# A change to a kernel

A Trainium2 kernel in raw Bass. Each change is traced through the code before it is run; then its result is given, and at the end why.

## The inputs

From the reference program:

~~~python
kernel_name = 'mk_seq_preln_d1_jaxref_r4_e4cb5b'
~~~

The reference program's inputs, by name, type and shape:

~~~text
L0_attn_x: float32 [8, 1024, 256]
L0_attn_ln1_g: float32 [256]
L0_attn_ln1_b: float32 [256]
L0_attn_ln2_g: float32 [256]
L0_attn_ln2_b: float32 [256]
L0_attn_Wr: float32 [256, 256]
L0_attn_Ww: float32 [256, 256]
L0_attn_Wk: float32 [256, 256]
L0_attn_Wv: float32 [256, 256]
L0_attn_Wo: float32 [256, 256]
L0_attn_time_decay: float32 [256]
L0_attn_time_first: float32 [256]
L0_attn_Wkey: float32 [1024, 256]
L0_attn_Wval: float32 [256, 1024]
L0_attn_Wrec: float32 [256, 256]
L0_ffn_expert_sel: float32 [32, 256]
L0_ffn_keys: float32 [32, 256, 128]
L0_ffn_values: float32 [32, 128, 256]
~~~

## The kernel

This version passes the check below. Parts that the changes do not touch are left out, as marked.

~~~python
from contextlib import ExitStack
import numpy as np
import concourse.bass as bass
from concourse import mybir
F32 = mybir.dt.float32
F32R = mybir.dt.float32r
BF16 = mybir.dt.bfloat16
U32 = mybir.dt.uint32
I32 = mybir.dt.int32
ALU = mybir.AluOpType
ACT = mybir.ActivationFunctionType
AX_X = mybir.AxisListType.X
P = 128
LN_EPS = 1e-5
WKV_EPS = 1e-8
B, S, D, F = 8, 1024, 256, 1024
E, DE, TOPK = 32, 128, 4
# ... lines 18 to 21 left out
KD = D // P
KF = F // P
assert S == 2 * TILE and D == 256
ROW = D + TOPK
BLOCK = 256
SUB = BLOCK // P
# ... lines 28 to 33 left out
RING = 8
UNIT = P
EARLY = ((N - TILE) * TOPK - E * (UNIT - 1)) // UNIT // (SUB * RING) * RING
UNITS = -(-((N * TOPK - E) // UNIT + E) // (SUB * RING)) * SUB * RING
NSTEPS = UNITS // SUB
NBLOCKS = UNITS
OUT_ROWS = N * TOPK
W = KD * DE + D
# ... lines 42 to 46 left out
HEAD = SUB * RING
assert FILL_SP == FILLS * FILL_RINGS and HEAD <= EARLY * SUB
LIST_ENDS, PLANNED = 1, 2
LATE_Y = RING // 2 * SUB * D
EXPERT_WORDS = RING * SUB * D + RING // 2 * SUB * (2 * KD * DE + ROW + 2 * KD * P + 2 * P) + SUB * TOPK + RING * SUB
# ... lines 52 to 58 left out
def after(eng, sem, count):
    if isinstance(count, int) and count <= 0:
        return
    eng.wait_ge(sem, count)
def program(nc, x, w_time, w_out, w_rec, w_key, w_val, ln_params, decay_in, sel_in, expert_in,
            consts_in, out, lists, expert_rows, residual):
    with ExitStack() as whole:
# ... lines 66 to 78 left out
        HALF = E * W * 4
# ... lines 80 to 82 left out
        values_hi = nc.alloc_sbuf_tensor_at("values_hi", [P, E, D], F32R, offset=arena_at + HALF - E * D * 4)
        experts_lo = nc.alloc_sbuf_tensor_at("experts_lo", [P, E, W], F32R, offset=arena_at + HALF)
# ... lines 85 to 89 left out
        plan_expert = keep("plan_expert", [P, UNITS], I32)
# ... lines 91 to 103 left out
        sent = [sem(f"sent_{r}") for r in range(RING)]
        y_done = sem("y_done")
        with ExitStack() as experts:
            running = expert_phase(nc, experts, sem, locals())
# ... lines 108 to 134 left out
def load_resid(eng, resid, residual, loaded, n):
    groups = slice(n * RESID_PIECE, (n + 1) * RESID_PIECE)
    eng.dma_start(resid[:, groups, :], residual[n * RESID_PIECE * P:(n + 1) * RESID_PIECE * P, :]
                  .rearrange("(g p) d -> p g d", p=P)).then_inc(loaded, 16)
def mix_phase(nc, mix, sem, g):
# ... lines 140 to 144 left out
    values_hi, experts_lo, experts_raw = g["values_hi"], g["experts_lo"], g["experts_raw"]
    plan_ready, resid, resid_loaded = g["plan_ready"], g["resid"], g["resid_loaded"]
    plan_read = g["plan_read"]
    plan_expert, plan_row, plan_mark, fill_row = (g[n] for n in ("plan_expert", "plan_row", "plan_mark",
# ... lines 149 to 257 left out
    ps = mix.enter_context(nc.psum_tensor("ps", [P, 8, 512], F32))
    TR, PR, VAL, MISC = 0, 2, 4, 6
# ... lines 260 to 286 left out
    def settled_on(eng, s, count):
        if isinstance(count, int):
            eng.wait_ge(s, count)
        else:
            with eng.register() as value:
                eng.reg_mov(value, count)
                eng.wait_ge(setup_v, 1)
                eng.wait_ge(s, value)
    def landed(eng, sems, p, pair, back, each=1):
        after(eng, sems[(p - back) % 2], 16 * each * (pair + (p - back) // 2 + 1))
# ... lines 297 to 310 left out
    def part(n):
        return slice(n * PART, (n + 1) * PART)
    def on_sync(sp):
# ... lines 314 to 323 left out
        def step(t, p, pair):
            has_t, has_u, has_v, has_next, _ = stages(t)
            if has_next:
                after(sp, xx_ready, t)
                sp.dma_start(x_sb[:, 1 - p], x[bass.ds((t + 1) * TILE, TILE), :]
                             .rearrange("(j p) d -> p j d", p=P)).then_inc(x_loaded[1 - p], 16)
            if has_v:
                after(sp, x1_ready, t - 1)
                sp.dma_start(residual[bass.ds((t - 2) * TILE, TILE), :]
# ... lines 333 to 346 left out
    def on_tensor(pe):
        def transposes(dst, src, k, ready):
            for j in range(J):
                mm = pe.transpose(ps[:, dst + k, j * P:(j + 1) * P], src[:, j, k * P:(k + 1) * P], ident)
            mm.then_inc(ready, 1)
        def passes(bank, w_parts, x_parts, n_k, ready):
# ... lines 353 to 355 left out
            for k in range(n_k):
                for w, m in ((w_hi, x_hi), (w_hi, x_lo), (w_lo, x_hi)):
                    mm = pe.matmul(bank, w(k), m(k), start=n == 0, stop=n == last)
                    n += 1
            mm.then_inc(ready, 1)
        def t1(tile, q):
            after(pe, xn1_ready, tile + 1)
            after(pe, xn2t_ready, 2 * tile - 2)
            after(pe, eg_exp, tile - 2)
            for k in range(KD):
                transposes(TR, xn1[:, q], k, t1_ready)
        def step(t, p, pair):
# ... lines 368 to 370 left out
            def second_transposes():
                if has_u:
                    for j in range(J):
                        pe.wait_ge(xn2_ready, J * U + j + 1)
                        for k in range(KD):
                            mm = pe.transpose(ps[:, TR + k, j * P:(j + 1) * P], xn2[:, j, k * P:(k + 1) * P], ident)
                            if j == J - 1:
                                mm.then_inc(t2_ready, 1)
            def branch_transposes():
                if has_v:
# ... lines 381 to 383 left out
                    for j in range(J):
                        for m in range(KD):
                            at = (j % 2) * D + m * P
                            mm = pe.transpose(ps[:, MISC + j // 2, at:at + P], th_c[:, m, j * P:(j + 1) * P], ident)
                    mm.then_inc(cmt_ready, 1)
            if isinstance(t, int) and t == 0:
                pe.wait_ge(loaded["ln"], 16)
                pe.wait_ge(loaded["t"], 16)
                for m in range(8):
# ... lines 393 to 395 left out
                    for k in range(KD):
                        mm = pe.matmul(ps[:, MISC, m:m + 1], raw_t[:, m // 2, k, (m % 2) * P:(m % 2 + 1) * P],
                                       ln[:, 1, k:k + 1], start=k == 0, stop=k == KD - 1)
                mm.then_inc(bias_done, 1)
                pe.wait_ge(split_lo, 1)
            if has_t:
                for m in range(8):
                    if m == 0:
                        after(pe, xn1t_ready, 2 * t + 2)
                        after(pe, kr_ready, KF * (t - 1) - 1)
                        after(pe, rank_used, t - 2)
                    elif m == 1:
                        after(pe, kr_ready, KF * (t - 1))
# ... lines 409 to 416 left out
                    c = slice((m % 2) * P, (m % 2 + 1) * P)
# ... lines 418 to 423 left out
            if isinstance(t, int) and t == 0:
# ... lines 425 to 430 left out
                for m in range(KD):
                    for k in range(KD):
                        mm = pe.matmul(ps[:, MISC + 1, D + KF + m:D + KF + m + 1],
                                       raw_r[:, k, m * P:(m + 1) * P], ln[:, 3, k:k + 1],
                                       start=k == 0, stop=k == KD - 1)
                mm.then_inc(bias_done, 1)
            def key(m):
# ... lines 438 to 441 left out
                if m < 2:
                    if has_t:
                        pe.wait_ge(ku_ready, 2 * t + m + 1)
                    elif m == 0:
                        after(pe, kr_ready, KF * U - 1)
                        pe.wait_ge(rank_used, V)
                    else:
                        after(pe, kr_ready, KF * U)
# ... lines 450 to 457 left out
            if has_v:
                after(pe, x3_ready, V + 1)
# ... lines 460 to 465 left out
            if has_u:
# ... lines 467 to 469 left out
                after(pe, x1_ready, U)
                for m in range(KD):
                    c = slice(m * P, (m + 1) * P)
                    passes(ps[:, MISC + m, :], (lambda k: wr_hi[:, k, c], lambda k: wr_lo[:, k, c]),
                           (lambda k: xn2t_hi[:, k, :], lambda k: xn2t_lo[:, k, :]), KD, rec_ready)
            if has_v:
# ... lines 476 to 480 left out
                for j in range(J):
                    for k in range(KD):
                        mm = pe.matmul(ps[:, TR, j * E:(j + 1) * E], x3t[:, k, j * P:(j + 1) * P],
                                       sel[:, k, :], start=k == 0, stop=k == KD - 1)
                mm.then_inc(logits_ready, 1)
            if has_next:
                t1(t + 1, 1 - p)
            def ranks():
# ... lines 489 to 493 left out
                for j in range(J + 1):
                    cols = ps[:, PR, j * E:(j + 1) * E]
                    for i in range(j):
                        mm = pe.matmul(cols, ones_bf[:], mask[:, i, :], start=i == 0,
                                       stop=j == J and i == j - 1)
                    if j < J:
                        mm = pe.matmul(cols, tri_bf[:], mask[:, j, :], start=j == 0, stop=True)
                mm.then_inc(rank_ready, 1)
            def outputs():
# ... lines 503 to 507 left out
                for j in range(J):
                    bank = ps[:, MISC + j // 2, (j % 2) * D:(j % 2 + 1) * D]
                    c = slice(j * P, (j + 1) * P)
                    for k in range(KD):
                        pe.matmul(bank, y_hi[:, k, c], wo_hi[:, k, :], start=k == 0, stop=False)
                        pe.matmul(bank, y_hi[:, k, c], wo_lo[:, k, :], start=False, stop=False)
                        mm = pe.matmul(bank, y_lo[:, k, c], wo_hi[:, k, :], start=False, stop=k == KD - 1)
                mm.then_inc(o_ready, 1)
            if has_u:
# ... lines 517 to 522 left out
                for f in range(KF):
# ... lines 524 to 528 left out
                    for m in range(KD):
                        bank = ps[:, VAL + m, :]
                        c = slice(m * P, (m + 1) * P)
# ... lines 532 to 536 left out
                    for m in range(KD):
                        mm = pe.matmul(ps[:, VAL + m, :], wv_hi[:, f, m * P:(m + 1) * P], k_lo[:, f, :],
                                       start=False, stop=f == KF - 1, skip_group_check=True)
                mm.then_inc(val_ready, 1)
# ... lines 541 to 545 left out
    def plan_sums(pe):
        pe.wait_ge(plan_counts, 1)
        for n, lhs in enumerate((ones_bf[0:PARTS, :], spread[:, 0, :])):
# ... lines 549 to 552 left out
    def on_scalar(act):
        def hi1(tile):
            for k in range(KD):
                act.wait_ge(t1_ready, 2 * tile + k + 1)
                act.activation(xn1t_hi[:, k, :], ps[:, TR + k, :], ACT.Copy).then_inc(hi1_ready, 1)
# ... lines 558 to 563 left out
        def step(t, p, pair):
# ... lines 565 to 567 left out
            if isinstance(t, int) and t == 0:
# ... lines 569 to 580 left out
                act.activation(wo_hi[:], raw_o[:], ACT.Copy).then_inc(split_hi, 1)
# ... lines 582 to 591 left out
            if has_u:
# ... lines 593 to 596 left out
                for k in range(KD):
                    act.wait_ge(t2_ready, 2 * U + k + 1)
                    act.activation(xn2t_hi[:, k, :], ps[:, TR + k, :], ACT.Copy).then_inc(hi2_ready, 1)
# ... lines 600 to 611 left out
            def square(m):
                if has_u:
                    act.wait_ge(kr_ready, KF * U + m + 1)
                    after(act, klo_ready, KF * U + m + 1 - KRING)
                    act.activation(ksq[:, m % KRING, :], kr[:, m % KRING, :], ACT.Square).then_inc(ksq_ready, 1)
                    act.activation(k_hi[:, m, :], kr[:, m % KRING, :], ACT.Square).then_inc(khi_ready, 1)
            def exponentials():
                if has_v:
                    act.wait_ge(logits_ready, V + 1)
                    after(act, mask_ready, V)
# ... lines 622 to 644 left out
            if has_v:
                for k in range(KD):
                    act.wait_ge(t3_ready, 2 * V + k + 1)
                    act.activation(x3t[:, k, :], ps[:, VAL + k, :], ACT.Copy).then_inc(x3t_ready, 1)
# ... lines 649 to 651 left out
            if has_next:
                after(act, xp_ready, t)
# ... lines 654 to 669 left out
            if has_t:
                for m in range(KD):
                    act.wait_ge(yprod_ready, 2 * t + m + 1)
                    act.activation(y_hi[:, m, :], th_r[:, m, :], ACT.Copy).then_inc(yhi_ready, 1)
            square(6)
            square(7)
            if isinstance(t, int) and t == 0:
                for n, (hi, raw) in enumerate(((wk_hi, raw_k), (wr_hi, raw_r), (wv_hi, raw_v))):
                    act.wait_ge(folded, n + 1)
                    act.activation(hi[:], raw[:], ACT.Copy).then_inc(split_hi, 1)
        def round_experts(first, end):
            act.wait_ge(val_ready, NT)
            for n in range(first, end):
                act.wait_ge(experts_loaded[n], 16)
                act.activation(values_hi[:, part(n), :], experts_raw[:, part(n), KD * DE:],
                               ACT.Copy).then_inc(experts_rounded, 1)
# ... lines 686 to 689 left out
    def on_vector(dve):
        def settled(s, n):
            settled_on(dve, s, n)
        def ln_stats(n, src, tile):
            after(dve, rs_ready[n], tile)
# ... lines 695 to 711 left out
        def split_experts(first, end):
            for n in range(first, end):
                dve.wait_ge(experts_rounded, n + 1)
                dve.tensor_tensor(experts_lo[:, part(n), KD * DE:], experts_raw[:, part(n), KD * DE:],
                                  values_hi[:, part(n), :].bitcast(F32),
# ... lines 717 to 723 left out
        def step(t, p, pair):
# ... lines 725 to 771 left out
            if has_u:
                dve.wait_ge(o_ready, U + 1)
                landed(dve, x1_stored, p, pair, 3)
                after(dve, x3_ready, U - 1)
# ... lines 776 to 877 left out
        def route(t, p, pair, V):
# ... lines 879 to 890 left out
            dve.tensor_copy(gates[:, bass.ds(V * J, J), :], top8[:, :, 0:TOPK])
# ... lines 892 to 899 left out
            after(dve, placed_ready, V)
# ... lines 901 to 978 left out
        def plan_head():
# ... lines 980 to 987 left out
            dve.tensor_copy(plan_expert[:, 0:HEAD], slot_f[:])
# ... lines 989 to 995 left out
        def plan_begin(dve):
# ... lines 997 to 1005 left out
            for c, row in enumerate((units_upto, offset, full_late)):
# ... lines 1007 to 1021 left out
        def plan_experts(dve):
            dve.wait_ge(plan_read, 1)
            dve.tensor_scalar(plan_mark[:, HEAD:UNITS], pe_[:], 1.0, float(SPACED), ALU.add, ALU.mult)
            dve.tensor_scalar(plan_expert[:, HEAD:UNITS], pe_[:], float(E - 1), None, ALU.min)
# ... lines 1026 to 1037 left out
    def on_gpsimd(pool):
        def ln_scale(n, tile):
            settled_on(pool, mv_ready[n], tile + 1)
# ... lines 1041 to 1050 left out
        def ln0_scale(tile, q):
            s = ln_step[0]
            settled_on(pool, mv_ready[0], tile + 1)
# ... lines 1054 to 1061 left out
            settled_on(pool, s, L0 * tile + 4)
# ... lines 1063 to 1065 left out
            pool.wait_ge(s, L0 * tile + 6)
            after(pool, xp_ready, tile - 1)
            pool.tensor_tensor(ratio[:, q, :], ln_a[:, 0, :], ln_d[:], ALU.mult)
            pool.tensor_tensor(rs[:, 0, :], ln_b[:], ln_d[:], ALU.mult).then_inc(s, 1)
            pool.wait_ge(s, L0 * tile + 7)
            pool.tensor_tensor(shift_n[:, 0, :], minus_mean[:, 0, :], rs[:, 0, :],
                               ALU.mult).then_inc(rs_ready[0], 1)
        def split(n, hi, lo, raw):
            pool.wait_ge(split_hi, n + 3)
            pool.tensor_tensor(lo[:], raw[:], hi[:].bitcast(F32), ALU.subtract).then_inc(split_rest, 1)
        def scatter(t, q, first, last):
            if not stages(t)[4]:
                return
            if first == 0:
                if isinstance(t, int) and t == NT + 2:
                    pool.wait_ge(area_cleared, 16 * (LIST_ROWS - OVERFLOW) // UNIT)
                settled_on(pool, slot_ready, t - 2)
            for n in range(first, last):
                pool.indirect_dma_start(
                    lists, bass.IndirectOffsetOnAxis(ap=slot[:, q, n:n + 1], axis=0),
                    rows[q][:, n // TOPK, :], None).then_inc(
                        last_scattered if isinstance(t, int) and t == NT + 2 else scattered[q], 16)
        def step(t, p, pair):
            has_t, has_u, has_v, has_next, _ = stages(t)
            U, V = t - 1, t - 2
            if isinstance(t, int) and t == 0:
                ln0_scale(t, 0)
            opening, closing, ending = (isinstance(t, int) and t == n for n in (NT - 1, NT, NT + 1))
            def places(tile):
                pool.wait_ge(place_ready, tile + 1)
                pool.tensor_tensor(chosen[:].rearrange("p (j k) e -> p j k e", j=J),
                                   chosen[:].rearrange("p (j k) e -> p j k e", j=J),
                                   place[:].unsqueeze(2).broadcast_to([P, J, TOPK, E]),
                                   ALU.mult).then_inc(placed_ready, 1)
            if has_u:
                ln_scale(1, U)
                if isinstance(t, int) and U == 0:
                    split(1, wr_hi, wr_lo, raw_r)
                    split(2, wv_hi, wv_lo, raw_v)
            if closing:
                places(V - 1)
            ahead = 5 if ending else 2
            scatter(t, 1 - p, 0, ahead)
            if has_u:
                pool.wait_ge(xn2_ready, J * (U + 1))
                pool.tensor_tensor(xp[:, 1 - p], xp[:, 1 - p], x_sb[:, 1 - p], ALU.add).then_inc(xx_ready, 1)
            if has_v:
                if not isinstance(V, int) or V > 0:
                    settled_on(pool, x3_ready, V)
                ln_scale(2, V)
            scatter(t, 1 - p, ahead, 6)
            if has_next:
                ln0_scale(t + 1, 1 - p)
            scatter(t, 1 - p, 6, 8)
            if has_t:
                for m in range(KD):
                    pool.wait_ge(thn_ready, 2 * t + m + 1)
                    pool.wait_ge(rden_ready, 2 * t + m + 1)
                    pool.tensor_tensor(th_r[:, m, :], th_r[:, m, :], u[:, m, :],
                                       ALU.mult).then_inc(yprod_ready, 1)
            scatter(t, 1 - p, 8, 16)
            if isinstance(t, int) and t == 0:
                split(0, wk_hi, wk_lo, raw_k)
            if has_v and not opening and not (isinstance(V, int) and V == NT - 1):
                places(V)
        run(pool, step)
    return on_sync, on_tensor, on_scalar, on_vector, on_gpsimd, plan_sums, plan
def expert_phase(nc, scope, sem, g):
    ident, plan_ready = g["ident"], g["plan_ready"]
    plan_expert, plan_row, plan_mark = g["plan_expert"], g["plan_row"], g["plan_mark"]
    lists, expert_rows = g["lists"], g["expert_rows"]
    scattered, last_scattered, filled, area_cleared, experts_split = (
        g[n] for n in ("scattered", "last_scattered", "filled", "area_cleared", "experts_split"))
    fill_row, zeros = g["fill_row"], g["zeros"]
    resid, residual, resid_loaded = g["resid"], g["residual"], g["resid_loaded"]
    def sb(name, shape, dt=F32):
        return scope.enter_context(nc.sbuf_tensor(name, shape, dt))
    def sems(name, n):
        return [sem(f"{name}_{i}") for i in range(n)]
    values_hi, experts_lo, experts_raw = g["values_hi"], g["experts_lo"], g["experts_raw"]
# ... lines 1146 to 1152 stand in the diff
    xr = sb("xr", [P, SLOTS, SUB, ROW])
    xt_hi, xt_lo = (sb(f"xt_{h}", [P, SLOTS, KD, BLOCK], F32R) for h in ("hi", "lo"))
    h_hi, h_lo = (sb(f"h_{h}", [P, SLOTS, BLOCK], F32R) for h in ("hi", "lo"))
    mark = sb("mark", [P, SUB, TOPK])
    dest = sb("dest", [P, RING, SUB], U32)
    assert nc.sbuf_base <= g["experts_end"]
    ps = scope.enter_context(nc.psum_tensor("ps2", [P, 8, 512], F32))
    XT, H, Y = 0, SLOTS, SLOTS + HBANKS
    rows_loaded = sems("rows_loaded", SLOTS)
    sent, y_done = g["sent"], g["y_done"]
    (xt_done, keyhi_ready, keylo_ready, h_done, xhi_ready, x_ready, hhi_ready, h_ready, ycopy_ready, mark_ready,
     dest_ready) = (sem(n) for n in ("xt_done keyhi_ready keylo_ready h_done xhi_ready x_ready hhi_ready "
                                     "h_ready ycopy_ready mark_ready dest_ready").split())
    def loop(eng, step, drain=0):
        with eng.Fori(1, NSTEPS // RING) as ring:
            for r in range(RING):
                step(RING * ring + r, r, ring)
        for i in range(NSTEPS, NSTEPS + drain):
            step(i, i % RING, i // RING)
    def raw_keys(e):
        return experts_raw[:, bass.ds(e, 1), 0:KD * DE].rearrange("p a w -> p (a w)")
    def of_units(eng, table, step, top):
        _, values = nc.values_load_multi_w_load_instructions(
            table[0:1, bass.ds(step * SUB, SUB)], engines=(eng.engine,), min_val=0, max_val=top,
            skip_runtime_bounds_check_because="make_plan writes all of the table, bounded, ahead of plan_ready")
        return values
    def enters(i):
        return not isinstance(i, int) or i < NSTEPS
    def lagging(i, lag):
        return not isinstance(i, int) or lag <= i < NSTEPS + lag
    def settled_on(eng, s, n, also=None):
        if isinstance(n, int):
            eng.wait_ge(s, n)
            if also:
                eng.wait_ge(also, n)
        else:
            with eng.register() as value:
                eng.reg_mov(value, n)
                eng.wait_ge(plan_ready, 1)
                eng.wait_ge(s, value)
                if also:
                    eng.wait_ge(also, value)
    def fill(eng, first):
        _, at = nc.values_load_multi_w_load_instructions(
            fill_row[0:1, first:first + FILLS], engines=(eng.engine,), min_val=0, max_val=OVERFLOW - UNIT)
        for row in at:
            eng.dma_start(lists[bass.ds(row, UNIT), :], zeros[:]).then_inc(filled, 16)
    def on_sync(sp):
        def step(i, r, ring):
            at = of_units(sp, plan_row, i, LIST_ROWS - UNIT)
            after(sp, x_ready, i - SLOTS + 1)
            for s, row in enumerate(at):
                sp.dma_start(xr[:, r % SLOTS, s, :], lists[bass.ds(row, UNIT), :]
                             ).then_inc(rows_loaded[r % SLOTS], 16)
        sp.wait_ge(plan_ready, LIST_ENDS)
        sp.wait_ge(scattered[0], 16 * NT // 2 * J * TOPK)
        sp.wait_ge(scattered[1], 16 * (NT // 2 - 1) * J * TOPK)
        for i in range(FILL_RINGS * RING):
            if i == RING:
                sp.wait_ge(plan_ready, PLANNED)
            step(i, i % RING, i // RING)
            if i % RING == RING - 1:
                fill(sp, i // RING * FILLS)
        with sp.Fori(FILL_RINGS, EARLY // RING) as ring:
            for r in range(RING):
                step(RING * ring + r, r, ring)
        sp.wait_ge(last_scattered, 16 * J * TOPK)
        sp.wait_ge(filled, 16 * E)
        sp.wait_ge(area_cleared, 16 * (LIST_ROWS - OVERFLOW) // UNIT)
# ... lines 1222 to 1228 stand in the diff
        def step(i, r, ring):
            if enters(i):
                pe.wait_ge(rows_loaded[r % SLOTS], 16 * SUB * (2 * ring + r // SLOTS + 1))
                for k in range(KD):
                    for s in range(SUB):
# ... lines 1234 to 1253 stand in the diff
                pe.wait_ge(x_ready, b + 1)
                after(pe, h_ready, b - HBANKS + 1)
                for s in range(SUB):
                    c = slice(s * P, (s + 1) * P)
                    n = 0
                    for k in range(KD):
                        for half, m in ((0, xt_hi), (0, xt_lo), (1, xt_hi)):
                            mm = pe.matmul(ps[:, H + q % HBANKS, c],
                                           keys[:, q, s, half, k * DE:(k + 1) * DE],
# ... lines 1263 to 1268 stand in the diff
                plan_sums(pe)
            if i == Y_LAG:
                pe.wait_ge(plan_read, 1)
                pe.wait_ge(experts_split, LOADS)
            step(i, i, 0)
        pe.wait_ge(plan_ready, PLANNED)
        loop(pe, step, drain=Y_LAG)
    def on_scalar(act):
        ends = []
        def step(i, r, ring):
            fills = isinstance(i, int) and i < FILL_RINGS * RING
            if fills and r == 0:
                e = FILL_SP + i // RING * FILLS
                _, ends[:] = nc.values_load_multi_w_load_instructions(
                    fill_row[0:1, e:e + FILLS], engines=(act.engine,), min_val=0, max_val=OVERFLOW - UNIT)
            if enters(i):
                q = r % SLOTS
                act.wait_ge(xt_done, i + 1)
# ... lines 1287 to 1302 stand in the diff
                    ins = act.activation(keys[:, q, s, 0, :], raw_keys(e), ACT.Copy)
                ins.then_inc(keyhi_ready, 1)
            if fills and r % (RING // FILLS) == 1:
                act.dma_start(lists[bass.ds(ends[r // (RING // FILLS)], UNIT), :], zeros[:]).then_inc(filled, 16)
        act.wait_ge(plan_ready, LIST_ENDS)
        for i in range(FILL_RINGS * RING):
            if i == RING:
                act.wait_ge(plan_ready, PLANNED)
            step(i, i % RING, i // RING)
        with act.Fori(FILL_RINGS, NSTEPS // RING) as ring:
            for r in range(RING):
                step(RING * ring + r, r, ring)
        for i in range(NSTEPS, NSTEPS + Y_LAG):
            step(i, i % RING, i // RING)
    def on_vector(dve):
        expert = {}
        def step(i, r, ring):
            if lagging(i, K_LAG):
                b, q = i - K_LAG, (r - K_LAG) % SLOTS
                if r == 0:
                    expert[b % RING if isinstance(b, int) else RING - 1] = of_units(dve, plan_expert, b, E - 1)
                dve.wait_ge(keyhi_ready, b + 1)
                for s, e in enumerate(expert[(r - K_LAG) % RING]):
                    ins = dve.tensor_tensor(keys[:, q, s, 1, :], raw_keys(e), keys[:, q, s, 0, :].bitcast(F32),
                                            ALU.subtract)
                ins.then_inc(keylo_ready, 1)
# ... lines 1329 to 1335 stand in the diff
                dve.wait_ge(xhi_ready, i + 1)
                dve.tensor_tensor(xt_lo[:, q].rearrange("p k b -> p (k b)"), ps[:, XT + q, :],
                                  xt_hi[:, q].rearrange("p k b -> p (k b)").bitcast(F32),
                                  ALU.subtract).then_inc(x_ready, 1)
                if r < RING - 1:
                    expert[r] = of_units(dve, plan_expert, i, E - 1)
            if lagging(i, H_LAG):
                b, q = i - H_LAG, (r - H_LAG) % SLOTS
                dve.wait_ge(hhi_ready, b + 1)
                dve.scalar_tensor_tensor(h_lo[:, q, :], ps[:, H + q % HBANKS, 0:BLOCK], 0.0,
                                         h_hi[:, q, :].bitcast(F32), ALU.max, ALU.subtract
                                         ).then_inc(h_ready, 1)
            if enters(i):
# ... lines 1349 to 1355 stand in the diff
        for i in range(RING):
            step(i, i, 0)
            if i in between:
                between[i](dve)
        dve.wait_ge(plan_ready, PLANNED)
# ... lines 1361 to 1368 stand in the diff
        for i in range(RING):
            step(i, i, 0)
        loop(pool, step)
        pool.wait_ge(last_scattered, 16 * J * TOPK)
        for r in range(RING):
            pool.wait_ge(sent[r], 16 * SUB * NSTEPS // RING)
    return on_sync, on_tensor, on_scalar, on_vector, on_gpsimd
def combine_phase(nc, scope, sem, g):
    gates, expert_rows, resid, out = g["gates"], g["expert_rows"], g["resid"], g["out"]
    resid_loaded = g["resid_loaded"]
    GROUPS = 2
    STEPS = N // P // GROUPS
    DEPTH = 8
    ye = scope.enter_context(nc.sbuf_tensor("ye", [P, DEPTH, GROUPS, TOPK, D], F32))
    ye_loaded = [sem(f"ye_loaded_{r}") for r in range(DEPTH)]
    stored = sem("stored")
    sum_step, diag_ready, pair_ready = (sem(n) for n in ("sum_step", "diag_ready", "pair_ready"))
    ident = g["ident"]
    ALONE, PAIR = 2, TOPK - 2
    ADDS = (ALONE + 1) * GROUPS
    DIAGS, BANKS = 4, 8
    diag = nc.alloc_sbuf_tensor_at("gate_diag", [P, DIAGS, GROUPS, PAIR, P], F32, offset=g["arena_at"] + g["HALF"])
    ps = scope.enter_context(nc.psum_tensor("ps3", [P, BANKS, 512], F32))
    assert DEPTH * GROUPS == RESID_PIECE
    sent, y_done = g["sent"], g["y_done"]
    def loop(eng, step):
        for i in range(DEPTH):
            step(i, i, 0)
        with eng.Fori(1, STEPS // DEPTH) as ring:
            for r in range(DEPTH):
                step(DEPTH * ring + r, r, ring)
    def on_sync(sp):
        def step(i, r, ring):
            tokens = GROUPS * P
            after(sp, sum_step, ADDS * (i - DEPTH + 1))
            sp.dma_start(ye[:, r], expert_rows[bass.ds(i * (tokens * TOPK), tokens * TOPK), :]
                         .rearrange("(g p k) d -> p g k d", p=P, k=TOPK)).then_inc(ye_loaded[r], 16)
        for r in range(RING):
            sp.wait_ge(sent[r], 16 * SUB * NSTEPS // RING)
        loop(sp, step)
    def on_vector(dve):
        def step(i, r, ring):
            if r == 0:
                first = isinstance(ring, int) and ring == 0
                dve.wait_ge(resid_loaded[not first], 16 * (RESID_AHEAD if first else RESID_PIECES - RESID_AHEAD))
            dve.wait_ge(ye_loaded[r], 16 * (ring + 1))
            for k in range(ALONE + 1):
                if k == ALONE:
                    dve.wait_ge(pair_ready, i + 1)
                for j in range(GROUPS):
                    if k > 0:
                        dve.wait_ge(sum_step, ADDS * i + (k - 1) * GROUPS + j + 1)
                    acc = resid[:, bass.ds(i * GROUPS + j, 1), :].rearrange("p a d -> p (a d)")
                    if k < ALONE:
                        dve.scalar_tensor_tensor(
                            acc, ye[:, r, j, k, :],
                            gates[:, bass.ds(i * GROUPS + j, 1), k:k + 1].rearrange("p a b -> p (a b)"),
                            acc, ALU.mult, ALU.add).then_inc(sum_step, 1)
                    else:
                        dve.tensor_tensor(acc, ps[:, r % BANKS, j * D:(j + 1) * D], acc,
                                          ALU.add).then_inc(sum_step, 1)
        loop(dve, step)
    def on_tensor(pe):
        def step(i, r, ring):
            pe.wait_ge(diag_ready, i + 1)
            pe.wait_ge(ye_loaded[r], 16 * (ring + 1))
            after(pe, sum_step, ADDS * (i - BANKS + 1))
            for j in range(GROUPS):
                for n in range(PAIR):
                    mm = pe.matmul(ps[:, r % BANKS, j * D:(j + 1) * D], diag[:, r % DIAGS, j, n, :],
                                   ye[:, r, j, ALONE + n, :], start=n == 0, stop=n == PAIR - 1)
            mm.then_inc(pair_ready, 1)
        loop(pe, step)
    def on_scalar(act):
        def diagonals(i, r):
            after(act, pair_ready, i - DIAGS + 1)
            for j in range(GROUPS):
                for n in range(PAIR):
                    ins = act.activation(
                        diag[:, r % DIAGS, j, n, :], ident, ACT.Copy,
                        scale=gates[:, bass.ds(i * GROUPS + j, 1), ALONE + n:ALONE + n + 1]
                        .rearrange("p a b -> p (a b)"))
            ins.then_inc(diag_ready, 1)
        def step(i, r, ring):
            diagonals(i, r)
            if isinstance(i, int) and i == 0:
                return
            store(i - 1, (r - 1) % DEPTH, ring if r else ring - 1)
        def store(i, r, ring):
# ... lines 1458 to 1464 stand in the diff
    return on_sync, on_tensor, on_scalar, on_vector
def kernel(**inputs):
    import concourse.bacc as bacc
    from concourse.bass_utils import run_bass_kernel_spmd
    a = {n.removeprefix("L0_attn_").removeprefix("L0_ffn_"): np.asarray(v) for n, v in inputs.items()}
    def rows_first(w, k):
        return w.T.reshape(k, P, -1).transpose(1, 0, 2)
    consts = np.zeros((P, C_END), np.float32)
    p = np.arange(P)
    consts[:, C_IDENT:C_IDENT + P] = np.eye(P)
    consts[:, C_TRI:C_TRI + P] = p[:, None] < p[None, :]
    consts[:, C_EXPERT:C_EXPERT + E] = np.arange(E)
    consts[:, C_LIST:C_LIST + E] = np.arange(E) * LIST
    consts[:, C_OUTROW:C_OUTROW + J * TOPK] = ((np.arange(J)[None, :, None] * P + p[:, None, None]) * TOPK
                                              + np.arange(TOPK) + SPACED).reshape(P, -1)
    consts[:, C_BLOCK:C_END] = np.arange(NBLOCKS)
    laid = {
        "x": a["x"].reshape(N, D),
        "w_time": np.stack([rows_first(a[n], KD) for n in ("Ww", "Wr", "Wk", "Wv")], axis=1),
        "w_out": rows_first(a["Wo"], KD),
        "w_rec": rows_first(a["Wrec"], KD),
        "w_key": rows_first(a["Wkey"], KD),
        "w_val": rows_first(a["Wval"], KF),
        "ln_params": np.stack([a[n].reshape(KD, P).T for n in ("ln1_g", "ln1_b", "ln2_g", "ln2_b")], axis=1),
        "decay_in": a["time_decay"].reshape(KD, P).T,
        "sel_in": rows_first(a["expert_sel"], KD),
        "expert_in": np.concatenate([a["keys"].reshape(E, KD, P, DE).transpose(2, 0, 1, 3).reshape(P, E, KD * DE),
                                     a["values"].transpose(1, 0, 2)], axis=2),
        "consts_in": consts,
    }
    nc = bacc.Bacc("TRN2", target_bir_lowering=False, num_devices=1)
    arrays, args = {}, {}
    for name, v in laid.items():
        arrays[f"in_{name}"] = np.ascontiguousarray(v)
        args[name] = nc.dram_tensor(f"in_{name}", v.shape, mybir.dt.from_np(v.dtype), kind="ExternalInput").ap()
    args["out"] = nc.dram_tensor("out_dram", (N, D), F32, kind="ExternalOutput").ap()
    args["lists"] = nc.dram_tensor("lists", (LIST_ROWS, ROW), F32, kind="Internal").ap()
    args["expert_rows"] = nc.dram_tensor("expert_rows", (N * TOPK, D), F32, kind="Internal").ap()
    args["residual"] = nc.dram_tensor("residual", (N, D), F32, kind="Internal").ap()
    program(nc, **args)
    r = run_bass_kernel_spmd(nc, [arrays], core_ids=[0])
    return r.results[0]["out_dram"].reshape(B, S, D)
~~~

## The check

Each version is built for the chip and then run in the instruction-level simulator with its race detector on. The run must end, and the outputs must be finite and agree with the reference within bounds. A version can fail by a data race, a semaphore race, a deadlock, NaN or inf, wrong values, a read of memory that it has not written, or a refusal by the build. The simulator fills memory that was never written with NaN and refuses most reads of bytes that still belong to an earlier tile. The race detector takes semaphore waits and drains, with what follows from them, as order. Queue order serves between TensorE's matmuls and transposes, except in the row-tile case below; on another engine it does not order a compute instruction's write after an earlier compute instruction's read, whatever the distance. It also counts as data races, when nothing orders them, two engines on one PSUM bank and 32-partition quadrant, reads included; two matmuls from different row tiles of one tiling mode into one bank and quadrant; and two Pool instructions in which different Q7 cores both read or both write the same 16 partitions, the cores being counted from each operand's start partition. A wait on an engine's compute instruction covers its earlier compute instructions. Most reads of SBUF or PSUM bytes last written under another tensor's name are refused, padding included.

## Change 1, to the kernel above

~~~diff
--- before.py
+++ after.py
@@ -1146,7 +1146,7 @@
     plan_read, (plan_sums, plan) = g["plan_read"], g["mixing"][5:]
     SLOTS = RING // 2
     K_LAG, H_LAG, Y_LAG = 1, 2, 4
-    HBANKS, YBANKS = 2, 2
+    HBANKS = 2
     assert nc.sbuf_base == g["experts_at"]
     y = sb("y", [P, RING, SUB, D])
     keys = sb("keys", [P, SLOTS, SUB, 2, KD * DE], F32R)
@@ -1222,7 +1222,7 @@
         with sp.Fori(EARLY // RING, NSTEPS // RING) as ring:
             for r in range(RING):
                 step(RING * ring + r, r, ring)
-        sp.wait_ge(y_done, NSTEPS)
+        sp.wait_ge(y_done, SUB * NSTEPS)
         for n in range(RESID_AHEAD, RESID_PIECES):
             load_resid(sp, resid, residual, resid_loaded[1], n)
     def on_tensor(pe):
@@ -1234,20 +1234,6 @@
                         mm = pe.transpose(ps[:, XT + r % SLOTS, k * BLOCK + s * P:k * BLOCK + (s + 1) * P],
                                           xr[:, r % SLOTS, s, k * P:(k + 1) * P], ident)
                 mm.then_inc(xt_done, 1)
-            if lagging(i, Y_LAG):
-                b, q = i - Y_LAG, (r - Y_LAG) % SLOTS
-                experts = of_units(pe, plan_expert, b, E - 1)
-                pe.wait_ge(h_ready, b + 1)
-                after(pe, ycopy_ready, b - YBANKS + 1)
-                for s, e in enumerate(experts):
-                    v_hi = values_hi[:, bass.ds(e, 1), :].rearrange("p a w -> p (a w)")
-                    v_lo = experts_lo[:, bass.ds(e, 1), KD * DE:].rearrange("p a w -> p (a w)")
-                    cols = ps[:, Y + q % YBANKS, s * D:(s + 1) * D]
-                    c = slice(s * P, (s + 1) * P)
-                    pe.matmul(cols, h_hi[:, q, c], v_hi, start=True, stop=False)
-                    pe.matmul(cols, h_hi[:, q, c], v_lo, start=False, stop=False)
-                    mm = pe.matmul(cols, h_lo[:, q, c], v_hi, start=False, stop=True)
-                mm.then_inc(y_done, 1)
             if lagging(i, H_LAG):
                 b, q = i - H_LAG, (r - H_LAG) % SLOTS
                 pe.wait_ge(keylo_ready, b + 1)
@@ -1263,6 +1249,19 @@
                                            m[:, q, k, c], start=n == 0, stop=n == 3 * KD - 1)
                             n += 1
                 mm.then_inc(h_done, 1)
+            if lagging(i, Y_LAG):
+                b, q = i - Y_LAG, (r - Y_LAG) % SLOTS
+                experts = of_units(pe, plan_expert, b, E - 1)
+                pe.wait_ge(h_ready, b + 1)
+                for s, e in enumerate(experts):
+                    v_hi = values_hi[:, bass.ds(e, 1), :].rearrange("p a w -> p (a w)")
+                    v_lo = experts_lo[:, bass.ds(e, 1), KD * DE:].rearrange("p a w -> p (a w)")
+                    cols = ps[:, Y + s, (q % 2) * D:(q % 2 + 1) * D]
+                    c = slice(s * P, (s + 1) * P)
+                    after(pe, ycopy_ready, SUB * (b - 1) + s + 1)
+                    pe.matmul(cols, h_hi[:, q, c], v_hi, start=True, stop=False)
+                    pe.matmul(cols, h_hi[:, q, c], v_lo, start=False, stop=False)
+                    pe.matmul(cols, h_lo[:, q, c], v_hi, start=False, stop=True).then_inc(y_done, 1)
         pe.wait_ge(plan_ready, LIST_ENDS)
         for i in range(RING):
             if i == 2:
@@ -1287,16 +1286,17 @@
                 act.activation(xt_hi[:, q].rearrange("p k b -> p (k b)"), ps[:, XT + q, :],
                                ACT.Copy).then_inc(xhi_ready, 1)
                 experts = of_units(act, plan_expert, i, E - 1)
-            if lagging(i, Y_LAG):
-                b, q = i - Y_LAG, (r - Y_LAG) % RING
-                act.wait_ge(y_done, b + 1)
-                after(act, sent[q], 16 * SUB * (ring if r >= Y_LAG else ring - 1))
-                act.activation(y[:, q].rearrange("p s d -> p (s d)"), ps[:, Y + q % YBANKS, :],
-                               ACT.Copy).then_inc(ycopy_ready, 1)
             if lagging(i, H_LAG):
                 b, q = i - H_LAG, (r - H_LAG) % SLOTS
                 act.wait_ge(h_done, b + 1)
                 act.activation(h_hi[:, q, :], ps[:, H + q % HBANKS, 0:BLOCK], ACT.Relu).then_inc(hhi_ready, 1)
+            if lagging(i, Y_LAG):
+                b, q = i - Y_LAG, (r - Y_LAG) % RING
+                after(act, sent[q], 16 * SUB * (ring if r >= Y_LAG else ring - 1))
+                for s in range(SUB):
+                    act.wait_ge(y_done, SUB * b + s + 1)
+                    act.activation(y[:, q, s, :], ps[:, Y + s, (q % 2) * D:(q % 2 + 1) * D],
+                                   ACT.Copy).then_inc(ycopy_ready, 1)
             if enters(i):
                 q = r % SLOTS
                 for s, e in enumerate(experts):
@@ -1329,7 +1329,7 @@
             if enters(i):
                 q = r % SLOTS
                 dve.wait_ge(rows_loaded[r % SLOTS], 16 * SUB * (2 * ring + r // SLOTS + 1))
-                after(dve, dest_ready, i)
+                after(dve, dest_ready, SUB * i)
                 dve.tensor_tensor(mark[:], xr[:, q, :, D:ROW],
                                   plan_mark[:, bass.ds(i * SUB, SUB)].unsqueeze(2).broadcast_to([P, SUB, TOPK]),
                                   ALU.subtract).then_inc(mark_ready, 1)
@@ -1349,7 +1349,7 @@
                 after(dve, sent[r], 16 * SUB * ring)
                 dve.wait_ge(mark_ready, i + 1)
                 dve.tensor_reduce(dest[:, r, :], mark[:], AX_X, ALU.min,
-                                  apply_absolute_value=True).then_inc(dest_ready, 1)
+                                  apply_absolute_value=True).then_inc(dest_ready, SUB)
         split_last, plan_begin, plan_counted, plan_experts, plan_rows = plan
         between = {0: plan_counted, 1: split_last, 2: plan_experts, 3: plan_rows}
         plan_begin(dve)
@@ -1361,8 +1361,8 @@
         loop(dve, step, drain=H_LAG)
     def on_gpsimd(pool):
         def step(i, r, ring):
-            settled_on(pool, ycopy_ready, i + 1, dest_ready)
             for s in range(SUB):
+                settled_on(pool, ycopy_ready, SUB * i + s + 1, dest_ready if s == 0 else None)
                 pool.indirect_dma_start(
                     expert_rows, bass.IndirectOffsetOnAxis(ap=dest[:, r, s:s + 1], axis=0), y[:, r, s, :],
                     None, bounds_check=OUT_ROWS - 1, oob_is_err=False).then_inc(sent[r], 16)
@@ -1458,7 +1458,7 @@
             act.wait_ge(sum_step, ADDS * (i + 1))
             act.dma_start(out[bass.ds(i * (GROUPS * P), GROUPS * P), :].rearrange("(g p) d -> p g d", p=P),
                           resid[:, bass.ds(i * GROUPS, GROUPS), :]).then_inc(stored, 16)
-        act.wait_ge(y_done, NSTEPS)
+        act.wait_ge(y_done, SUB * NSTEPS)
         loop(act, step)
         store(STEPS - 1, DEPTH - 1, STEPS // DEPTH - 1)
         act.wait_ge(stored, 16 * STEPS)
~~~

### Trace

1. The hunks in order.
   - `HBANKS = 2`: the name `YBANKS` goes.
   - SP tail: the `y_done` wait becomes `SUB * NSTEPS`.
   - PE: the Y block moves behind the H block. The output becomes bank `Y + s`, half `q % 2`; the `ycopy_ready` wait and the `y_done` increment become per unit.
   - ACT: the Y copy moves behind the Relu and is split in two, with per-unit waits and increments.
   - DVE: the `mark` guard becomes `SUB * i`, and the reduce increments `dest_ready` by `SUB`.
   - Pool: one wait per unit, with `dest_ready` only at `s == 0`.
   - Combine, ACT: the `y_done` wait becomes `SUB * NSTEPS`.

2. Constants. N = 8192, so (32768 − 32)//128 = 255, plus 32 is 287, rounded up to 288 units. SUB = 2, RING = 8, NSTEPS = 144. `XT, H, Y = 0, SLOTS, SLOTS + HBANKS` gives XT banks 0–3, H banks 4–5 and Y = 6, so `Y + s` is 6 or 7. Half `q % 2` starts at column 0 or 256; 256 fp32 is 1024 bytes, and the output ends inside its 2 KiB bank.
   `YBANKS` has no remaining use in the printed lines: both of its readers were rewritten.

3. Do PE and ACT index the same half? PE has q = (r − 4) % 4 and ACT has q = (r − 4) % 8. At r = 4 both are 0, at r = 0 both are 4 mod their ring (0 and 4), at r = 7 both are 3. Parity equals b % 2 in each case, so the copy reads what the matmuls wrote.

4. Can PE write bank 6 while ACT reads its other half? That would be a collision: the Trainium skill's PSUM page counts bank by quadrant, not address. PE has `after(pe, ycopy_ready, SUB * (b - 1) + s + 1)`.
   - b = 0: the counts are −1 and 0, skipped; nothing has been copied yet.
   - b = 1: s = 0 waits for 1 (copy of block 0, unit 0, from bank 6), and s = 1 waits for 2 (unit 1, from bank 7).
   - b = 70: the waits are 139 and 140, exactly that bank's copies of block 69.
   - b = 143: 285 and 286.

   ACT waits for `SUB * b + s + 1` of `y_done` before reading. While ACT reads bank 6, PE may write bank 7. Each bank therefore alternates strictly between PE and ACT.

5. Does `start=True` disturb the other half? It clears written-bits over the whole bank, as the same PSUM page states, but leaves the data. The other half's group ended with `stop=True` and, by step 4, has been copied out. No open group shares the bank.

6. First use of bank 7 now comes at step 4 rather than step 5. Could an earlier phase still read it? Before any Y matmul PE runs `pe.wait_ge(h_ready, b + 1)`. `h_ready` comes from DVE after its earlier instructions, and DVE waited for `hhi_ready` from ACT, covering ACT's earlier ones. PE also waits for `plan_read` at `i == Y_LAG`. The mix-phase readers on DVE and ACT lie behind those waits.

7. The Relu now precedes the Y copy: is `h_hi` overwritten while PE reads it? At step i ACT writes the slot of block i − 2, whose former occupant is i − 6. At step i − 1 ACT waited on `y_done` up to `2*(i-5)+2`, which covers block i − 6 altogether. At i = 6 it overwrites block 0 after having waited for block 1's units. DVE's `h_lo` write waits for `hhi_ready` of that Relu, so it inherits this order. DVE's old read of `h_hi` lies before `h_ready`, which PE waited for ahead of those Y matmuls.

8. Does the reorder affect `keys`, `xt_hi` or the H banks? ACT's key write for block i follows the Relu's `h_done` wait for i − 1 blocks, covering block i − 4's matmuls. `xt_hi` slot i − 4 is covered by the `h_done` wait at step i − 2. H bank reuse still waits `h_ready, b - HBANKS + 1`, unchanged. These orders stand without the Y copy's old position.

9. Deadlock? PE step i runs T(i), H(i−2), Y(i−4).
   - H(i−2) needs `keylo_ready` i−1 (DVE step i−1, from ACT's keys at step i−2) and `x_ready` i−1.
   - Y(i−4) needs `h_ready` i−3 (DVE step i−2) and the copy of i−5 (ACT step i−1).
   - ACT step i−1 needs H(i−3) and Y(i−5), both from PE step i−1.

   At i = 4, Y(0) needs `h_ready` 1, from DVE step 2. In the drain, i = 144…147, Y covers 140…143, with H ending at 145. All edges go backwards.

10. `dest_ready`. After block i's reduce it stands at 2(i + 1). The `mark` guard of 2i demands reduce i − 1: 2 at i = 1, 286 at i = 143. Pool at `s == 0` waits for 2i + 1; before reduce i the value is 2i, after it 2i + 2, so only that reduce satisfies it. Unit 1 uses the same `dest` write, already waited for by the same queue.
    Is an increment of 2 acceptable on a compute instruction? The general pages state 1 as the usual step for compute semaphores, while larger immediates occur on DMA. No printed line shows a builder check against 2; this remains a small doubt. Only DVE increments the semaphore, in order, so no ambiguous increment arises.

11. Pool scatter. For unit 0 `ycopy_ready` must reach 2i + 1, for unit 1 2i + 2. The first scatter reads `y[:, r, 0, :]` while ACT may be writing `y[:, r, 1, :]`, which is disjoint. Before reusing a slot ACT waits once for `sent[q]` at `16 * SUB * (...)`, which covers both DMAs of the previous trip: 32 for block 8 at r = 4 of ring 1. DVE's rewrite of `dest[:, r, :]` has the same full count. In the symbolic case `also=None` merely skips the second wait.

12. Tails. PE increments `y_done` twice per block, 288 in all, so `SUB * NSTEPS` on SP and ACT still means every Y matmul. The SP `resid` loads and ACT's diagonals over `experts_lo` therefore follow all expert reads. Combine's PE writes wait for `diag_ready`, behind ACT's last Y copies. No other wait on `y_done` is printed; lines 108–134 are left out.

13. Forecast: no failing place was found. The riskiest access is the PE write into a bank whose other half ACT reads; `after(pe, ycopy_ready, SUB * (b - 1) + s + 1)` closes it. The residual doubt is the compute increment of 2. The version should pass.

Verdict before the run: it passes the check (chance of passing: 91 in 100).

### Result

The version passed the check. It also gave the right result on a Trainium2 chip.

## Why change 1 passed

A near version failed with a data race:

~~~text
PsumBankConflict: PSUM bank conflict (core 0): Activation READ(ps2) and the earlier PE WRITE(ps2) both use PSUM bank 6, partitions 0-31, and nothing orders them: the earlier instruction is PE instruction #3846 and engine Activation is only synchronized with PE instructions through #3843.
Prior Instruction I-4038 :  PE Matmult out=[dt.float32@ps2_set+3328:[[4096, 128], [1, 256]]] in=[dt.float32r@values_hi_49_set:R[PE_tmp_4026][[8192, 128], [1, 256]], dt.float32r@h_lo_set+128:[[1024, 128], [1, 128]]] start_tensor_calc=False stop_tensor_calc=True tile_size=(128, 128) tile_position=(0, 0)  update:S[y_done]++1
[cut]
~~~

From that version to this one:

~~~diff
--- before.py
+++ after.py
@@ -1147,5 +1147,5 @@
     SLOTS = RING // 2
     K_LAG, H_LAG, Y_LAG = 1, 2, 4
-    HBANKS, YBANKS = 2, 2
+    HBANKS = 2
     assert nc.sbuf_base == g["experts_at"]
     y = sb("y", [P, RING, SUB, D])
@@ -1254,10 +1254,10 @@
                 experts = of_units(pe, plan_expert, b, E - 1)
                 pe.wait_ge(h_ready, b + 1)
-                after(pe, ycopy_ready, SUB * (b - YBANKS + 1))
                 for s, e in enumerate(experts):
                     v_hi = values_hi[:, bass.ds(e, 1), :].rearrange("p a w -> p (a w)")
                     v_lo = experts_lo[:, bass.ds(e, 1), KD * DE:].rearrange("p a w -> p (a w)")
-                    cols = ps[:, Y + q % YBANKS, s * D:(s + 1) * D]
+                    cols = ps[:, Y + s, (q % 2) * D:(q % 2 + 1) * D]
                     c = slice(s * P, (s + 1) * P)
+                    after(pe, ycopy_ready, SUB * (b - 1) + s + 1)
                     pe.matmul(cols, h_hi[:, q, c], v_hi, start=True, stop=False)
                     pe.matmul(cols, h_hi[:, q, c], v_lo, start=False, stop=False)
@@ -1296,5 +1296,5 @@
                 for s in range(SUB):
                     act.wait_ge(y_done, SUB * b + s + 1)
-                    act.activation(y[:, q, s, :], ps[:, Y + q % YBANKS, s * D:(s + 1) * D],
+                    act.activation(y[:, q, s, :], ps[:, Y + s, (q % 2) * D:(q % 2 + 1) * D],
                                    ACT.Copy).then_inc(ycopy_ready, 1)
             if enters(i):
~~~

The risk comes from splitting the Y block into units. ACT may start copying unit 0 when `y_done` reaches `SUB * b + 1`, while PE is still issuing unit 1.

In the near version both units of a block shared bank `Y + q % YBANKS`, in different columns `s * D`. The message shows the pair. The PE output at `ps2_set+3328` is 6*512 + 256: bank 6, column 256, which is unit 1. The ACT read synchronises through PE instruction #3843, and the write is #3846, the last of the three unit-1 matmuls, which nothing orders against the read. The PSUM page gives the rule: two engines collide on a bank and quadrant even at disjoint columns.

This version puts each unit in its own bank, `ps[:, Y + s, (q % 2) * D:(q % 2 + 1) * D]`, in both the PE and the ACT lines. When ACT reads unit 0 in bank 6, unit 1's matmuls write bank 7.

The other half of bank 6 belongs to the next block. `after(pe, ycopy_ready, SUB * (b - 1) + s + 1)` holds PE back until the same unit of the previous block is copied out, so the two engines take turns on each bank. For b = 1 the waits are 1 and 2.

A run with the new banks but the old per-block wait is not run.

The trace in hindsight. The forecast was right. Step 4 decided it: it tested the bank rather than the bytes and matched each PE wait with the copy of the same bank. Step 5 rightly kept the finished half safe from `start=True`. Step 10 left open whether a compute increment of 2 is accepted; the build, the check and the chip run accept it. Step 6 partly rests on mix-phase and planning lines that are left out; the pass reports no conflict there.

To carry over. When a completion signal is split so that a reader starts on part of a PSUM result, check that the part still being written lies in another bank, since disjoint columns of one bank and quadrant still collide; then check that the wait for reuse counts the copy from that same bank.
